# A change to a kernel

A Trainium2 kernel in raw Bass for eight cores. Each change is traced through the code before it is run; then its result is given, and at the end why.

## The inputs

From the reference program:

~~~python
kernel_name = 'mk_conv_preact_d2_conv_nhwc192_r2_f5de6b'
~~~

The reference program's inputs, by name, type and shape, before any split over the cores:

~~~text
x: float32 [16, 32, 32, 96]
L0_conv_Wq: float32 [96, 8, 32]
L0_conv_bq: float32 [8, 32]
L0_conv_Wk: float32 [98, 8, 32]
L0_conv_bk: float32 [8, 32]
L0_conv_Wv: float32 [98, 8, 32]
L0_conv_bv: float32 [8, 32]
L0_conv_Wo: float32 [8, 32, 96]
L0_conv_bo: float32 [96]
L1_conv_A: float32 [96, 96]
L1_conv_Bv: float32 [96]
L1_conv_Cv: float32 [96]
L1_conv_Dv: float32 [96]
L1_conv_res_scale: float32 [1]
~~~

## The kernel

This version passes the check below. Parts that the changes do not touch are left out, as marked.

~~~python
import concourse.bass as bass
from concourse import mybir
from contextlib import ExitStack
def after(eng, semaphore, count):
    if count > 0:
        eng.wait_ge(semaphore, count)
def scan_pieces(chunks, length, groups, ends_first):
    pieces, place, last = [], {}, length - 1
    def piece(name, powers, c0, c1, j, shift, src_j, *needs):
        place[name] = len(pieces)
        pieces.append((powers, c0, c1, j, shift, src_j, max([place[n] + 1 for n in needs], default=0)))
    def inside(c):
        return f"inside{next(n for n, (c0, c1) in enumerate(groups) if c0 <= c < c1)}.{last}"
    def end(c, powers):
        before = inside(0) if c == 1 else f"end{c - 1}"
        piece(f"end{c}", powers, c, c + 1, length - len(powers), 1, last, before, *([inside(c)] if inside(c) in place else []))
    for j in range(1, length):
        for n, (c0, c1) in enumerate(groups):
            if ends_first and (j, n) == (last, len(groups) - 1):
                end(1, [length])
            piece(f"inside{n}.{j}", [1], c0, c1, j, 0, j - 1, *([f"inside{n}.{j - 1}"] if j > 1 else []))
    for c in range(1, chunks):
# ... lines 23 to 31 left out
def pieces_through(pieces, chunk):
    return max(n for n, p in enumerate(pieces) if p[1] <= chunk < p[2]) + 1
def conv_attention_scan(nc, ins, out, shape, heads, depth, groups):
    B, H, W, C = shape
    f32 = mybir.dt.float32
    ALU, ACT, AX = mybir.AluOpType, mybir.ActivationFunctionType, mybir.AxisListType
    P = 128
    N_TOK = H * W
    HP, WP = H + 2, W + 2
    BR, BC = 4, 8
    KR, KC = BR + 2, BC + 2
    NB, NQ, NK, KPAD = W // BC, BR * BC, KR * KC, 64
    STRIPS = H // BR
    SLOTS = B * STRIPS
    HG = heads // 2
    QC = NB * NQ
    CA = C + 3
    NSEQ = H + W + 2
    CHUNK = 4
    CHUNKS = H // CHUNK
    HALF = H // 2
    MEMBERS = C // groups
    NJ = N_TOK // P
    K_ROWS = [[(0, 6), (6, 8), (14, 10), (24, 10)], [(0, 10), (10, 12), (22, 12)]]
    VALUE_BUFS = 3
    V_ROWS, V_PAIRS = [(0, 12), (12, 24), (24, HP)], NB // 2
    V_KEYS = KC * max(r1 - r0 for r0, r1 in V_ROWS)
    WIN_SLOTS = [-1, 0, 3, 7, 8, 10]
    V_SLOTS = [0, 1, 1, 2, 4, 5, 7, 8, 9, 10, 11, 12]
    EPS, SCALE = 1e-5, float(depth) ** -0.5
    PADS = 2
# ... lines 63 to 66 left out
    PLACES = ("early", "mid", "late", "end")
    JOBS = {(-1, n): job for n, job in enumerate([("XT", 0, 0), ("XT", 0, 1), ("G1", 0), ("K", 0, 0, 0), ("K", 0, 0, 1)])}
# ... lines 69 to 73 left out
    ORDER = sorted(JOBS, key=lambda at: (at[0], PLACES.index(at[1]) if at[0] >= 0 else at[1]))
    def drained_by_act(job):
        return job[0] == "XT" or (job[0] == "K" and job[3] == 0)
    def done_at(job):
        return [JOBS[at] for at in ORDER].index(job) + 1
    def drains_to(job):
        return sum(drained_by_act(JOBS[at]) == drained_by_act(job) for at in ORDER[:done_at(job)])
    ctx = ExitStack()
    with ctx:
        def sb(name, dims, dt=f32):
            return ctx.enter_context(nc.sbuf_tensor(name, dims, dt))
        def pb(name, banks=1):
            return ctx.enter_context(nc.psum_tensor(name, [P, 512 * banks], f32))
        def sem(name):
            return ctx.enter_context(nc.semaphore(name))
        fixed_in = sb("fixed_in", [P, P + KPAD])
        ident = fixed_in[:, 0:P]
# ... lines 91 to 105 left out
        POWER = {1: A1, 2: A2, 3: A3, 4: A4}
# ... lines 107 to 109 left out
        by_token = sb("by_token", [P, 2, NJ * C])
# ... lines 111 to 118 left out
        DS = depth + 1
# ... lines 120 to 127 left out
        x1 = sb("x1", [C, 2, N_TOK])
# ... lines 129 to 131 left out
        mean2 = gn2[:, :, 0:1]
        blank = sb("blank", [P, P])
        minus_half = sb("minus_half", [C, 1])
        s_bv = sb("s_bv", [C, 2, 1])
        b_bv = sb("b_bv", [C, 2, 1])
        s_dr = sb("s_dr", [C, 2, 1])
        state = sb("state", [C, 2, CHUNKS, CHUNK, NSEQ])
        gain = sb("gain", [C, 2, 2])
        direct = sb("direct", [C, 2, 2, H])
        weighed_lines = sb("weighed_lines", [C, 2, 2, H])
        c_diag = sb("c_diag", [C, C])
        own = sb("own", [C, 2, N_TOK])
# ... lines 144 to 147 left out
        pt_ps, op_ps, qt_ps, scan_ps, v_ps, job_ps = (pb(n) for n in ("pt_ps", "op_ps", "qt_ps", "scan_ps", "v_ps", "job_ps"))
        SCAN_BANKS = [[scan_ps], [v_ps, score_banks[0], qt_ps, score_banks[1]]]
        OUT_BANKS = [[job_ps, pt_ps], [op_ps, scan_ps]]
        LAST = SLOTS - 1
        def halves(s):
            return (0, 1) if s == LAST else (None,)
        def count(s, g):
            return s + 1 + (g or 0)
        def heads_of(g):
            return slice(0, heads) if g is None else slice(HG * g, HG * g + HG)
        def pairs_of(g):
            return range(HG) if g is None else range(HG // 2 * g, HG // 2 * (g + 1))
        def scores_of(g):
            banks = score_ps[:, :].rearrange("p (r h k) -> p r h k", r=2, k=KPAD)[:, :, 0:HG, 0:NK]
            return banks if g is None else banks[:, g:g + 1]
        def by_bank(ap, g):
            n = 2 if g is None else 1
            return ap.rearrange("p (r h) k -> p r h k", r=n)
        def pt_bank(g):
            return job_ps if g == 1 else pt_ps
        def o_bank(g):
            return op_ps if g is None else score_banks[g]
        def ot_bank(g):
            return qt_ps[:, 2 * QC:4 * QC] if g is None else pt_bank(g)
        def proj_bank(s):
            return v_ps[0:C, 0:QC] if s in (LAST - 2, LAST) else op_ps[0:C, 3 * QC:4 * QC]
        NORM_ROWS = [(0, 2 * BR + 1), (2 * BR + 1, H)]
        BANK_OF = {("XT", 0, 1): score_banks[0], ("K", 0, 0, 1): pt_ps, ("K", 0, 1, 1): scan_ps} | {("K", 1, part, 1): scan_ps for part in range(len(K_ROWS[1]))}
# ... lines 176 to 190 left out
        in_act = [sem("in_act0"), sem("in_act1")]
        scan_mm = [sem("scan_mm0"), sem("scan_mm1")]
        scan_add = [sem("scan_add0"), sem("scan_add1")]
        gain_ready = sem("gain_ready")
        own_ready = [sem("own_ready0"), sem("own_ready1")]
        down_weighed = [sem("down_weighed0"), sem("down_weighed1")]
        down_pool = [sem("down_pool0"), sem("down_pool1")]
        along_weighed, down_dve = sem("along_weighed"), sem("down_dve")
        dr2 = sem("dr2")
        line_terms = [sem("line_terms0"), sem("line_terms1")]
        lines_added = [sem("lines_added0"), sem("lines_added1")]
        last_lines, y_ready = sem("last_lines"), sem("y_ready")
        out_done, out_copied = sem("out_done"), sem("out_copied")
        tiles_done, tiles_copied = sem("tiles_done"), [sem("tiles_copied0"), sem("tiles_copied1")]
        stored = sem("stored")
        power_done, power_made = sem("power_done"), sem("power_made")
# ... lines 207 to 213 left out
        DRIFT_IN, SCAN_IN = 80, 32
# ... lines 215 to 217 left out
        def key_part(i, part, keys):
            r0, n = K_ROWS[i][part]
            return keys.rearrange("p (r w) -> p r w", w=WP)[:, r0:r0 + n, :]
        def key_bank(i, part, bank):
            n = K_ROWS[i][part][1]
            return bank[:, 0:n * WP].rearrange("p (r w) -> p r w", w=WP)
        def value_parts(s):
            i, n = divmod(s, STRIPS)
            parts = [(len(V_ROWS) * i + g, max(r0, BR * n), min(r1, BR * n + KR)) for g, (r0, r1) in enumerate(V_ROWS)]
            return [p for p in parts if p[1] < p[2]]
        def loads_of(s):
            return 16 * sum(2 * len(value_parts(n)) for n in range(s % VALUE_BUFS, s + 1, VALUE_BUFS))
        def groups_at(slot):
            return [g for g in range(len(WIN_SLOTS)) if WIN_SLOTS[g] == slot]
        def pairs_at(slot):
            return [m for m in range(len(V_SLOTS)) if V_SLOTS[m] == slot]
        def drained(job):
            return act_drained if drained_by_act(job) else dve_drained
        def by_head(scores):
            return scores.rearrange("p (h k) -> p h k", k=KPAD)
        def pair_at(j):
            return 2 * (j % 2) + j // 2
        def columns(i, t0, t1):
            return state[:, i].rearrange("c a j n -> c (a j) n")[:, t0:t1, 0:W]
        def rows(i, t0, t1):
            return state[:, i].rearrange("c a j n -> c (a j) n")[:, t0:t1, W:W + H]
        def diagonal(i, k):
            return state[:, i].rearrange("c a j n -> c (a j) n")[:, :, W + H + k]
        DOWN_CHUNKS = [[(0, 4), (4, 8)], [(0, 2), (2, 4), (4, 6)]]
        LAST_CHUNKS = (6, 8)
        LINE_CHUNKS = [(0, 3), (3, 6), (6, 8)]
        TILES = N_TOK // P
        def diagonals(i):
            return state[:, i].rearrange("c a j n -> c n (a j)")[:, W + H:W + H + 2]
        LINES = [slice(0, (W + 1) * (H - 1) + 1, W + 1), slice(W - 1, (W - 1) * H + 1, W - 1)]
        SCAN_GROUPS = [(0, 2), (2, 5), (5, 8)]
        PIECES = [scan_pieces(CHUNKS, CHUNK, [(0, 4), (4, 8)], False), scan_pieces(CHUNKS, CHUNK, SCAN_GROUPS, True)]
        SCAN_FROM = SLOTS - 4
        SCAN_AT = [(SCAN_FROM, 4)] + [(SLOTS - 3, k) for k in range(1, 4)] + [(SLOTS - 2, k) for k in range(4)] + [(LAST, 2)]
        TAIL_PIECES = range(len(SCAN_AT), len(PIECES[0]))
        NORM2_SLOT = STRIPS + 2
        def pieces_at(s, k):
            return [SCAN_AT.index((s, k))] if (s, k) in SCAN_AT else []
        def scan_bank(i, p):
            powers_, c0, c1 = PIECES[i][p][:3]
            bank, n = SCAN_BANKS[i][p % len(SCAN_BANKS[i])], (c1 - c0) * len(powers_)
            return bank[0:C, 0:n * NSEQ].rearrange("c (a j n) -> c a j n", j=len(powers_), n=NSEQ)
        ROUNDS = [[(T1, None, A1)], [(A2, T1, A1), (T2, A1, T1)], [(A3, T1, A2), (A4, T2, A2)]]
        POWER_SLOT = 3
        block = ctx.enter_context(nc.Block())
        def line_part(k, c0, c1):
            first, step = LINES[k].start, LINES[k].step
            return slice(first + step * CHUNK * c0, first + step * (CHUNK * c1 - 1) + 1, step)
        def chunk_rows(c0, c1):
            return slice(W * CHUNK * c0, W * CHUNK * c1)
        def down(i, c0, c1):
            return columns(i, CHUNK * c0, CHUNK * c1)
        def along(i, c0, c1):
            return rows(i, CHUNK * c0, CHUNK * c1).rearrange("c w h -> c h w")
        def by_rows(ap):
            return ap.rearrange("c (h q j) -> c h q j", q=W // NJ, j=NJ)
        def y_half(u):
            n = NJ // 2
            return y_cm[:, :].rearrange("c j (h q) -> c h q j", q=W // NJ)[:, :, :, n * u:n * u + n]
        def half_of(ap, u):
            n = NJ // 2
            return by_rows(ap)[:, :, :, n * u:n * u + n]
        @block.sync
        def _(sp):
            sp.dma_start(ident, ins["constants"][:, 0:P]).then_inc(norm_in, 16)
            half = slice(NJ // 2 * C, NJ * C)
            sp.dma_start(by_token[:, 0, half], x_v[0][:, half]).then_inc(x_halves[1], 16)
            sp.dma_start(weights[:, :, :].rearrange("c k n -> c (k n)"), ins["weights"]).then_inc(weights_in, 16)
            sp.dma_start(xp[C:CA, 0, :], ins["pos_k"]).then_inc(pos_in[0], 16)
            for r in range(2):
                sp.dma_start(wv_rows[:, P * r:P * r + P].rearrange("c (g n) -> c g n", g=2), ins["rows"][:, 0:heads * depth].rearrange("c (g r n) -> c r g n", g=2, r=2)[:, r])\
                    .then_inc(drift_in, 16)
            sp.dma_start(pos, ins["rows"][:, heads * depth:]).then_inc(drift_in, 16)
            for hg in range(2):
                sp.dma_start(wo[2 * depth * hg:2 * depth * (hg + 1)], ins["wo"].rearrange("(r n) (g c) -> n g r c", r=2, g=2)[:, hg]).then_inc(drift_in, 16)
            sp.dma_start(fixed_in[:, P:], ins["constants"][:, P:]).then_inc(mask_in, 16)
            sp.dma_start(vecs[:, :], ins["vectors"]).then_inc(scan_in, 16)
            sp.dma_start(powers[:, A1, :], ins["A"]).then_inc(scan_in, 16)
            sp.dma_start(by_token[:, 1, :], x_v[1]).then_inc(x_loaded, 16)
            sp.dma_start(xp[C:CA, 1, :], ins["pos_k"]).then_inc(pos_in[1], 16)
            def load_values(s):
                after(sp, pv_done, s - VALUE_BUFS + 1)
                for g, r0, r1 in value_parts(s):
                    sp.wait_ge(v_ready, V_PAIRS * (g + 1))
                    n, first = divmod(s, STRIPS)[1], V_ROWS[g % len(V_ROWS)][0]
                    dst, src = KC * (r0 - BR * n), KC * (r0 - first)
                    for e in range(2):
                        sp.dma_start(v_sb[KPAD * e + dst:KPAD * e + dst + KC * (r1 - r0), s % VALUE_BUFS, :, e].rearrange("k b j d -> k b (j d)"),
                                     v_tok[src:src + KC * (r1 - r0), g % 2, :, e].rearrange("k b j d -> k b (j d)")).then_inc(v_loaded[s % VALUE_BUFS], 16)
            sp.wait_ge(values_zeroed, 1)
            sp.wait_ge(ones_made, 1)
            for s in range(SLOTS):
                load_values(s)
            for u in range(2):
                sp.wait_ge(out_copied, u + 1)
                half = slice(NJ // 2 * C * u, NJ // 2 * C * (u + 1))
                sp.dma_start(y_v[0][:, half], by_token[:, 0, half]).then_inc(stored, 16)
            for u in range(2):
                sp.wait_ge(tiles_copied[u], 1)
                n = TILES // 2
                sp.dma_start(y_t[1][:, n * u:n * u + n, :], by_token[:, 1, n * C * u:n * C * (u + 1)].rearrange("p (t c) -> p t c", c=C)).then_inc(stored, 16)
            sp.wait_ge(stored, 16 * 4)
        @block.tensor
        def _(pe):
# ... lines 327 to 342 left out
            def queries(s):
                i, n = divmod(s, STRIPS)
                after(pe, ot_ready, s - 3)
                pe.wait_ge(xp_ready, 2 * i + (1 if n < 2 else 2))
                src = xp_img[i][:, 1 + BR * n:1 + BR * n + BR, 1:W + 1].rearrange("p r (b c) -> p r b c", c=BC)
                for hg in range(2):
                    dst = qt_ps[:, QC * hg:QC * hg + QC].rearrange("p (b r c) -> p r b c", b=NB, c=BC)
                    done = nc.tensor.matmul(dst, wq[:, P * hg:P * hg + P], src, start=True, stop=True)
                done.then_inc(q_done, 1)
# ... lines 352 to 362 left out
            def transposes(s, g=None):
                pe.wait_ge(exped, count(s, g))
                after(pe, pt_ready, s)
                if g == 1:
                    pe.wait_ge(drained(JOBS[ORDER[-1]]), drains_to(JOBS[ORDER[-1]]))
                for j in pairs_of(g):
                    src = probs[:, s % 2, 2 * j:2 * j + 2, :].rearrange("p h k -> p (h k)")
                    done = nc.tensor.transpose(pt_bank(g)[:, P * j:P * j + P], src, ident)
                done.then_inc(transposed, 1)
# ... lines 372 to 384 left out
            def turn(s, g=None):
                pe.wait_ge(o_ready, count(s, g))
                if g is None:
                    after(pe, ot_ready, s)
                    pe.wait_ge(q_ready, min(s + 4, SLOTS))
                for half in range(2) if g is None else [g]:
                    done = nc.tensor.transpose(ot_bank(g)[:, QC * half:QC * half + QC], o_sb[:, s % 2, P * half:P * half + P], ident)
                done.then_inc(turned, 1)
# ... lines 393 to 406 left out
            def group_statistics(bank, stats):
                stats = stats[:, :, :].rearrange("c k n -> c (k n)")
                n = stats.shape[1]
                for m in range(MEMBERS):
                    done = nc.tensor.matmul(bank[0:C, n * m:n * m + n], members[:, m, :], stats, start=True, stop=True)
                return done
# ... lines 413 to 457 left out
            def scan_product(i, p):
                nb = len(SCAN_BANKS[i])
                terms, c0, c1, _, shift, src_j, needs = PIECES[i][p]
                if p == 0:
                    pe.wait_ge(power_made, len(ROUNDS))
                    pe.wait_ge(in_pool[i], 2 - i)
                if i == 0 and p < 2:
                    pe.wait_ge(in_dve[0], p + 1)
                    pe.wait_ge(in_act[0], p + 1)
                if i == 1 and p < 3:
                    pe.wait_ge(in_dve[1], p + 2)
                    pe.wait_ge(in_act[1], p + 1)
                after(pe, scan_add[i], max(needs, p - nb + 1))
                for j, power in enumerate(terms):
                    done = nc.tensor.matmul(scan_bank(i, p)[:, :, j, :], powers[:, POWER[power], :], state[:, i, c0 - shift:c1 - shift, src_j, :],
                                            start=True, stop=True)
                done.then_inc(scan_mm[i], 1)
            def out_transposes(u):
                pe.wait_ge(y_ready, u + 1)
                for j in range(NJ // 2):
                    done = nc.tensor.transpose(OUT_BANKS[0][u][:, C * j:C * j + C], y_cm[:, u * (NJ // 2) + j, :], ident[0:C, 0:C])
                done.then_inc(out_done, 1)
            def tile(t):
                return OUT_BANKS[1][2 * t // TILES][:, C * (t % (TILES // 2)):C * (t % (TILES // 2) + 1)]
            def open_tiles(u):
                nc.tensor.matmul(tile(TILES // 2 * u), blank[:, :], blank[:, 0:C], start=True, stop=False)
            def out_own(t0, t1):
                group = next(n for n, (c0, c1) in enumerate(LINE_CHUNKS) if t1 <= c1)
                pe.wait_ge(lines_added[1], 2 + 2 * min(group + 1, len(LINE_CHUNKS) - 1))
                pe.wait_ge(down_pool[1], next((n + 1 for n, (_, c1) in enumerate(DOWN_CHUNKS[1]) if t1 <= c1), len(DOWN_CHUNKS[1])))
                if t1 == TILES:
                    pe.wait_ge(last_lines, 2)
                for t in range(t0, t1):
                    done = nc.tensor.matmul(tile(t), own[:, 1, P * t:P * t + P], ident[0:C, 0:C], start=False, stop=t % (TILES // 2) == TILES // 2 - 1)
                if t1 % (TILES // 2) == 0:
                    done.then_inc(tiles_done, 1)
            def out_rows(u):
                pe.wait_ge(scan_add[1], len(PIECES[1]))
                for h in range(H // 2 * u, H // 2 * (u + 1)):
                    part = slice(W * (h % CHUNK), W * (h % CHUNK) + W)
                    nc.tensor.matmul(tile(h // CHUNK)[part], rows(1, 0, W)[:, :, h], c_diag[:, :], start=False, stop=False)
            def keep_busy(n, bank):
                for _ in range(n):
                    nc.tensor.matmul(bank[:, 0:P], blank[:, :], blank[:, :], start=True, stop=True)
# ... lines 502 to 586 left out
            scan_product(0, next(rest))
            keep_busy(4, job_ps)
            scan_product(0, next(rest))
            keep_busy(2, job_ps)
            pe.wait_ge(dr_made, 1)
            for p in range(len(PIECES[1])):
                scan_product(1, p)
                if p == 17:
                    out_transposes(0)
            pe.wait_ge(averaged2, 1)
            open_tiles(0)
            pe.wait_ge(scan_add[0], len(PIECES[0]))
            open_tiles(1)
            out_transposes(1)
            out_own(0, 3)
            out_rows(0)
            out_own(3, 4)
            out_rows(1)
            out_own(4, 6)
            out_own(6, TILES)
        @block.scalar
        def _(act):
            def windows(g):
                i, part = divmod(g, len(V_ROWS))
                r0, r1 = V_ROWS[part]
                act.wait_ge(xp_ready, 2 * i + 2)
                after(act, v_done, V_PAIRS * (g - 1))
                first = xp_img[i][:, r0:r1, 0:KC]
                src = bass.AP(tensor=first.tensor, offset=first.offset, ap=[first.ap[0], [BC, NB], [WP, r1 - r0], [1, KC]])
                nc.scalar.activation(xw[:, g % 2, :, 0:KC * (r1 - r0)].rearrange("p b (r w) -> p b r w", w=KC), src, ACT.Copy).then_inc(win_ready, 1)
            def exps(s, g=None):
                act.wait_ge(shifted, count(s, g))
                pr = probs[:, s % 2, heads_of(g), 0:NK]
                nc.scalar.activation(pr, pr, ACT.Exp, scale=SCALE).then_inc(exped, 1)
            def q_copy(s):
                after(act, scored, s - 1)
                act.wait_ge(q_done, s + 1)
                nc.scalar.activation(q_sb[:, s % 2].rearrange("p g q -> p (g q)"), qt_ps[:, 0:2 * QC], ACT.Copy).then_inc(q_ready, 1)
            def v_copy(m):
                g, pair = divmod(m, V_PAIRS)
                n = KC * (V_ROWS[g % len(V_ROWS)][1] - V_ROWS[g % len(V_ROWS)][0])
                readers = [s for s in range(SLOTS) if g - 2 in [part[0] for part in value_parts(s)]]
                for s in readers[-VALUE_BUFS:]:
                    act.wait_ge(v_loaded[s % VALUE_BUFS], loads_of(s))
                act.wait_ge(v_done, m + 1)
                nc.scalar.activation(v_tok[0:n, g % 2, 2 * pair:2 * pair + 2].rearrange("k b e j d -> k (b e j) d")[:, :, 0:depth],
                                     v_ps[0:n, :].rearrange("k (h d) -> k h d", d=depth), ACT.Copy)\
                    .then_inc(v_ready, 1)
            def pt_copy(s, g=None):
                after(act, pv_done, s - 1)
                act.wait_ge(transposed, count(s, g))
                j0, j1 = pairs_of(g)[0], pairs_of(g)[-1] + 1
                nc.scalar.activation(pt_sb[:, s % 2, j0:j1].rearrange("p j b q -> p (j b q)"), pt_bank(g)[:, P * j0:P * j1], ACT.Copy)\
                    .then_inc(pt_ready, 1)
            def ot_copy(s, g=None):
                after(act, projected, s - 1)
                act.wait_ge(turned, count(s, g))
                h0, h1 = (0, 2) if g is None else (g, g + 1)
                nc.scalar.activation(ot_sb[:, s % 2, h0:h1].rearrange("p g q -> p (g q)"), ot_bank(g)[:, QC * h0:QC * h1], ACT.Copy).then_inc(ot_ready, 1)
# ... lines 646 to 658 left out
            def job_slot(s, where):
                job = JOBS.get((s, where), ("none",))
                if job[0] not in ("XT", "K") or not drained_by_act(job):
                    return
                if job == ("XT", 1, 0):
                    act.wait_ge(xp_ready, 2)
                    act.wait_ge(res_ready, 1)
                drain_job(job)
            def scan_inputs(i, t0, t1):
                act.wait_ge(scale2, i + 1)
                tokens = x1[:, i, :].rearrange("c (h w) -> c h w", w=W)
                nc.scalar.activation(rows(i, t0, t1).rearrange("c w h -> c h w"), tokens[:, :, t0:t1], ACT.Identity, bias=b_bv[:, i, :], scale=s_bv[:, i, :])\
                    .then_inc(in_act[i], 1)
            def own_part(i):
                act.wait_ge(gain_ready, 2 * (i + 1))
                nc.scalar.activation(own[:, i, :], x1[:, i, :], ACT.Identity, bias=gain[:, i, 1:2], scale=gain[:, i, 0:1]).then_inc(own_ready[i], 1)
            def weigh_down(i, c0, c1):
                act.wait_ge(scan_add[i], pieces_through(PIECES[i], c1 - 1))
                after(act, down_pool[0], i * len(DOWN_CHUNKS[0]))
                dst = weighed[:, 0, chunk_rows(c0, c1)].rearrange("c (h w) -> c h w", w=W)
                nc.scalar.activation(dst, down(i, c0, c1), ACT.Copy, scale=cvec).then_inc(down_weighed[i], 1)
            def weigh_along(c0, c1):
                act.wait_ge(scan_add[0], pieces_through(PIECES[0], c1 - 1))
                dst = weighed[:, 1, :].rearrange("c (h w) -> c w h", w=W)[:, CHUNK * c0:CHUNK * c1, :]
                nc.scalar.activation(dst, rows(0, CHUNK * c0, CHUNK * c1), ACT.Copy, scale=cvec).then_inc(along_weighed, 1)
            def weigh_lines(i, c0, c1):
                act.wait_ge(scan_add[i], pieces_through(PIECES[i], c1 - 1))
                part = slice(CHUNK * c0, CHUNK * c1)
                nc.scalar.activation(weighed_lines[:, i, :, part], diagonals(i)[:, :, part], ACT.Copy, scale=cvec).then_inc(line_terms[i], 1)
            def out_copy(u):
                act.wait_ge(out_done, u + 1)
                n = NJ // 2 * C
                nc.scalar.activation(by_token[:, 0, u * n:u * n + n], OUT_BANKS[0][u][:, 0:n], ACT.Copy).then_inc(out_copied, 1)
            def tiles_copy():
                act.wait_ge(tiles_done, 2)
                n = TILES // 2 * C
                nc.scalar.activation(by_token[:, 1, n:2 * n], OUT_BANKS[1][1][:, 0:n], ACT.Copy).then_inc(tiles_copied[1], 1)
            half = slice(0, NJ // 2 * C)
            act.dma_start(by_token[:, 0, half], x_v[0][:, half]).then_inc(x_halves[0], 16)
            act.wait_ge(stats1_done, 1)
            drain_job(("XT", 0, 0))
# ... lines 700 to 705 left out
            act.wait_ge(drift_done, 2)
            nc.scalar.activation(drift[:, :], scan_ps[0:2, 0:C], ACT.Copy, scale=-1.0).then_inc(drift_made, 1)
            act.wait_ge(pos_in[0], 16)
            act.wait_ge(borders_zeroed, 1)
# ... lines 710 to 755 left out
            weigh_lines(0, 0, CHUNKS)
            own_part(1)
            weigh_along(*DOWN_CHUNKS[0][1])
            weigh_down(1, *DOWN_CHUNKS[1][0])
            weigh_lines(1, *LINE_CHUNKS[0])
            weigh_down(1, *DOWN_CHUNKS[1][1])
            out_copy(0)
            weigh_down(1, *DOWN_CHUNKS[1][2])
            weigh_lines(1, *LINE_CHUNKS[1])
            out_copy(1)
            tiles_copy()
        @block.vector
        def _(dve):
            def add_mask(s, g=None):
                after(dve, transposed, s - 1)
                dve.wait_ge(scored, s + 1)
                nc.vector.tensor_tensor(by_bank(probs[:, s % 2, heads_of(g), 0:NK], g), scores_of(g), by_bank(mask[:, heads_of(g)], g), ALU.add)\
                    .then_inc(masked, 1)
            def maxima(s, g=None):
                dve.wait_ge(masked, count(s, g))
                after(dve, shifted, s - 1)
                nc.vector.tensor_reduce(mx[:, s % 2, heads_of(g)], probs[:, s % 2, heads_of(g), 0:NK], AX.X, ALU.max).then_inc(maxed, 1)
            def normalize_heads(s, g=None):
                order = "p (h d) -> p h d"
                by_heads = o_bank(g)[:, 0:heads * DS].rearrange(order, d=DS)[:, heads_of(g)]
                dve.wait_ge(pv_done, count(s, g))
                nc.vector.reciprocal(rsum[:, s % 2, heads_of(g)].unsqueeze(2), by_heads[:, :, depth:DS]).then_inc(recipd, 1)
                after(dve, turned, s - 1)
                dve.wait_ge(recipd, count(s, g))
                o_heads = by_heads[:, :, 0:depth]
                nc.vector.tensor_tensor(o_sb[:, s % 2, :].rearrange(order, d=depth)[:, heads_of(g)], o_heads,
                                        rsum[:, s % 2, heads_of(g)].unsqueeze(2).broadcast_to(list(o_heads.shape)), ALU.mult).then_inc(o_ready, 1)
            def add_residual(s):
                i, n = divmod(s, STRIPS)
                if n == 0:
                    dve.wait_ge(res_ready, i + 1)
                dve.wait_ge(projected, s + 1)
                part = slice(BR * W * n, BR * W * (n + 1))
                order = "c (r b k) -> c b r k"
                nc.vector.tensor_tensor(x1[:, i, part].rearrange(order, b=NB, k=BC),
                                        proj_bank(s).rearrange("c (b r k) -> c b r k", b=NB, k=BC),
                                        x_res[:, i, part].rearrange(order, b=NB, k=BC), ALU.add).then_inc(x1_ready, 1)
            def moments2(i, k):
                n = N_TOK // STATS2
                dve.wait_ge(x1_ready, STRIPS * i + (k + 1) * STRIPS // STATS2)
                nc.vector.bn_stats(stats2[:, i, k, :], x1[:, i, n * k:n * k + n]).then_inc(stats2_done, 1)
            def group_moments(gn, bank, parts, averaged, made):
                nc.vector.bn_aggr(gn[:, 0:2], bank[0:C, 0:MEMBERS * parts * 6]).then_inc(averaged[0], 1)
                dve.wait_ge(*averaged)
                nc.vector.tensor_scalar(gn[:, 2:3], gn[:, 1:2], EPS, None, ALU.add).then_inc(made, 1)
            def normalize(i, part):
                r0, r1 = NORM_ROWS[part]
                dve.wait_ge(rstd1, i + 1)
                nc.vector.tensor_scalar(xp_img[i][0:C, 1 + r0:1 + r1, 1:W + 1], x_cm[:, W * r0:W * r1].rearrange("c (h w) -> c h w", w=W),
                                        gn1[:, 0:1], gn1[:, 3:4], ALU.subtract, ALU.mult).then_inc(xp_ready, 1)
            def drain_keys(job):
                _, i, part, hg = job
                bank = BANK_OF.get(job, job_ps)
                dve.wait_ge(job_done, done_at(job))
                r0, n = K_ROWS[i][part]
                dst = k_bd[:, i, hg, :, WP * r0:WP * (r0 + n)]
                nc.vector.tensor_tensor(dst, bank[:, 0:WP * n].unsqueeze(1).broadcast_to([P, 2, WP * n]),
                                        parity[:, :].unsqueeze(2).broadcast_to([P, 2, WP * n]), ALU.mult).then_inc(dve_drained, 1)
            def job_slot(s, where):
                job = JOBS.get((s, where), ("none",))
                if job[0] == "K" and not drained_by_act(job):
                    drain_keys(job)
                elif job[0] in ("G1", "G2"):
                    dve.wait_ge(job_done, done_at(job))
                    gn, parts, made = (gn1, 2, guarded1) if job[0] == "G1" else (gn2[:, job[1], :], STATS2, guarded2)
                    group_moments(gn, job_ps, parts, (dve_drained, drains_to(job)), made)
            def scales(i):
                gn = gn2[:, i, :]
                dve.wait_ge(dr_made, 1)
                dve.wait_ge(rstd2, i + 1)
                nc.vector.tensor_tensor(s_bv[:, i, :], gn[:, 3:4], bvec, ALU.mult)
                nc.vector.scalar_tensor_tensor(b_bv[:, i, :], gn[:, 3:4], minus_b, mean2[:, i, :], ALU.mult, ALU.mult).then_inc(scale2, 1)
            def scan_inputs(i, t0, t1):
                dve.wait_ge(scale2, i + 1)
                tokens = x1[:, i, :].rearrange("c (h w) -> c h w", w=W)
                nc.vector.tensor_scalar(columns(i, t0, t1), tokens[:, t0:t1], mean2[:, i, :], s_bv[:, i, :], ALU.subtract, ALU.mult)\
                    .then_inc(in_dve[i], 1)
            def scan_sum(i, p):
                dve.wait_ge(scan_mm[i], p + 1)
                terms, c0, c1, j = PIECES[i][p][:4]
                dst = state[:, i, c0:c1, j:j + len(terms), :]
                nc.vector.tensor_tensor(dst, dst, scan_bank(i, p), ALU.add).then_inc(scan_add[i], 1)
            def add_down(c0, c1):
                dve.wait_ge(scan_add[1], len(PIECES[1]))
                dve.wait_ge(lines_added[1], 2)
                part = own[:, 1, chunk_rows(c0, c1)].rearrange("c (h w) -> c h w", w=W)
                nc.vector.scalar_tensor_tensor(part, down(1, c0, c1), cvec, part, ALU.mult, ALU.add).then_inc(down_dve, 1)
            def add_lines(c0, c1):
                dve.wait_ge(down_dve, 1)
                for k in range(2):
                    part = own[:, 1, line_part(k, c0, c1)]
                    nc.vector.scalar_tensor_tensor(part, diagonal(1, k)[:, CHUNK * c0:CHUNK * c1], cvec, part, ALU.mult, ALU.add).then_inc(last_lines, 1)
            def tiles_copy():
                dve.wait_ge(tiles_done, 1)
                n = TILES // 2 * C
                nc.vector.tensor_copy(by_token[:, 1, 0:n], OUT_BANKS[1][0][:, 0:n]).then_inc(tiles_copied[0], 1)
            def power_copy(r):
                dve.wait_ge(power_done, r + 1)
                first, n = ROUNDS[r][0][0], len(ROUNDS[r])
                assert [x[0] for x in ROUNDS[r]] == list(range(first, first + n))
                nc.vector.tensor_copy(powers[:, first:first + n, :].rearrange("c k n -> c (k n)"), scan_ps[0:C, 0:C * n]).then_inc(power_made, 1)
            nc.vector.memset(blank[:, :], 0.0).then_inc(blank_zeroed, 1)
            dve.wait_ge(norm_in, 16)
            nc.vector.tensor_reduce(parity[:, :], ident.rearrange("p (a e d) -> p e a d", e=2, d=depth), AX.XY, ALU.add).then_inc(parity_made, 1)
            of_group = ident[0:C, 0:C].rearrange("p (g m) -> p m g", m=MEMBERS).unsqueeze(3)
            nc.vector.tensor_copy(members[:, :, :].rearrange("p m (g k) -> p m g k", k=MEMBERS),
                                  of_group.broadcast_to([C, MEMBERS, groups, MEMBERS])).then_inc(members_made, 1)
            for u, bank in enumerate((job_ps, score_banks[0])):
                dve.wait_ge(job_done, u + 1)
                nc.vector.bn_stats(stats1[:, u, :], bank[0:C, :]).then_inc(stats1_done, 1)
            dve.wait_ge(act_drained, drains_to(("XT", 0, 1)))
            dve.wait_ge(job_done, done_at(("G1", 0)))
# ... lines 873 to 950 left out
                    scan_sum(0, next(rest))
            for p in range(len(PIECES[1])):
                scan_sum(1, p)
            add_down(*LAST_CHUNKS)
            add_lines(*LINE_CHUNKS[-1])
            tiles_copy()
        @block.gpsimd
        def _(pool):
            def shift(s, g=None):
                pool.wait_ge(maxed, count(s, g))
                scores = probs[:, s % 2, heads_of(g), 0:NK]
                nc.gpsimd.tensor_tensor(scores, scores, mx[:, s % 2, heads_of(g)].unsqueeze(2).broadcast_to(list(scores.shape)), ALU.subtract)\
                    .then_inc(shifted, 1)
            def inverse_root(gn, made):
                nc.gpsimd.tensor_tensor(gn[:, 3:4], gn[:, 2:3], minus_half[:, :], ALU.pow).then_inc(made, 1)
            def add_down(i, n):
                part = chunk_rows(*DOWN_CHUNKS[i][n])
                pool.wait_ge(own_ready[i], 1)
                pool.wait_ge(down_weighed[i], n + 1)
                nc.gpsimd.tensor_tensor(own[:, i, part], own[:, i, part], weighed[:, 0, part], ALU.add).then_inc(down_pool[i], 1)
            def scan_inputs(i):
                pool.wait_ge(scale2, i + 1)
                for k, line in enumerate(LINES[:2 - i]):
                    nc.gpsimd.tensor_scalar(diagonal(i, k), x1[:, i, line], mean2[:, i, :], s_bv[:, i, :], ALU.subtract, ALU.mult)\
                        .then_inc(in_pool[i], 1)
            def drift_scale(i):
                pool.wait_ge(rstd2, i + 1)
                pool.wait_ge(dr_made, 1)
                nc.gpsimd.tensor_tensor(s_dr[:, i, :], gn2[:, i, 3:4], drvec, ALU.mult).then_inc(dr2, 1)
            def gains(i):
                pool.wait_ge(dr2, i + 1)
                nc.gpsimd.tensor_scalar(gain[:, i, 0:1], s_dr[:, i, :], 2.0, 1.0, ALU.mult, ALU.add).then_inc(gain_ready, 1)
                nc.gpsimd.tensor_scalar(gain[:, i, 1:2], s_dr[:, i, :], -2.0, mean2[:, i, :], ALU.mult, ALU.mult).then_inc(gain_ready, 1)
            def own_lines(i):
                pool.wait_ge(dr2, i + 1)
                for k, line in enumerate(LINES):
                    nc.gpsimd.tensor_scalar(direct[:, i, k, :], x1[:, i, line], mean2[:, i, :], s_dr[:, i, :], ALU.subtract, ALU.mult)\
                        .then_inc(line_terms[i], 1)
            def add_lines(i, source, c0, c1):
                for k in range(2):
                    part = own[:, i, line_part(k, c0, c1)]
                    nc.gpsimd.tensor_tensor(part, part, source[:, k, CHUNK * c0:CHUNK * c1], ALU.add).then_inc(lines_added[i], 1)
            def finish(u):
                pool.wait_ge(along_weighed, len(DOWN_CHUNKS[0]))
                pool.wait_ge(lines_added[0], 4)
                nc.gpsimd.tensor_tensor(y_half(u), half_of(weighed[:, 1, :], u), half_of(own[:, 0, :], u), ALU.add).then_inc(y_ready, 1)
            def residual(i):
                if i == 1:
                    pool.wait_ge(act_drained, drains_to(("XT", 1, 1)))
                nc.gpsimd.tensor_tensor(x_res[:, i, :], x_cm[:, :], fixed[:, :], ALU.add).then_inc(res_ready, 1)
            nc.gpsimd.memset(minus_half[:, :], -0.5).then_inc(pads_zeroed, 1)
            nc.gpsimd.memset(probs[:, :, :, :], 0.0).then_inc(pads_zeroed, 1)
            nc.gpsimd.memset(xp[0:C, 0, :], 0.0).then_inc(borders_zeroed, 1)
            pool.wait_ge(pads_zeroed, PADS)
            pool.wait_ge(guarded1, 1)
# ... lines 1006 to 1012 left out
            nc.gpsimd.tensor_tensor(fixed[:, :].rearrange("c (h w) -> c h w", w=W), of_columns.broadcast_to([C, H, W]),
                                    of_rows.broadcast_to([C, H, W]), ALU.add).then_inc(fixed_made, 1)
            pool.wait_ge(fixed_made, 1)
            for s in range(1, SLOTS):
# ... lines 1017 to 1025 left out
                if s == LAST:
                    pool.wait_ge(own_ready[0], 1)
                    pool.wait_ge(line_terms[0], 2)
                    add_lines(0, direct[:, 0], 0, CHUNKS)
                if s == NORM2_SLOT + 1:
                    pool.wait_ge(guarded2, 1)
                    inverse_root(gn2[:, 0, :], rstd2)
                    scan_inputs(0)
                    drift_scale(0)
                if s == SCAN_FROM:
                    own_lines(0)
                    gains(0)
            pool.wait_ge(lines_added[0], 2)
            add_down(0, 0)
            pool.wait_ge(guarded2, 2)
            inverse_root(gn2[:, 1, :], rstd2)
            scan_inputs(1)
            drift_scale(1)
            gains(1)
            own_lines(1)
            add_down(0, 1)
            pool.wait_ge(down_pool[0], len(DOWN_CHUNKS[0]))
            pool.wait_ge(line_terms[0], 3)
            add_lines(0, weighed_lines[:, 0], 0, CHUNKS)
            pool.wait_ge(own_ready[1], 1)
            pool.wait_ge(line_terms[1], 2)
            add_lines(1, direct[:, 1], 0, CHUNKS)
            finish(0)
            pool.wait_ge(lines_added[1], 2)
            add_down(1, 0)
            finish(1)
            add_down(1, 1)
            pool.wait_ge(down_pool[1], 2)
            pool.wait_ge(line_terms[1], 3)
            add_lines(1, weighed_lines[:, 1], *LINE_CHUNKS[0])
            add_down(1, 2)
            pool.wait_ge(down_pool[1], 3)
            pool.wait_ge(lines_added[1], 4)
            pool.wait_ge(line_terms[1], 4)
            add_lines(1, weighed_lines[:, 1], *LINE_CHUNKS[1])
CORES, GROUPS = 8, 32
def shape_constants(h, w):
    import numpy as _np
    br, bc, pad = 4, 8, 64
    kr, kc = br + 2, bc + 2
    r, q, a, b = _np.meshgrid(_np.arange(br), _np.arange(bc), _np.arange(kr), _np.arange(kc), indexing="ij")
    near = (a >= r) & (a <= r + 2) & (b >= q) & (b <= q + 2)
    mask = _np.full((br * bc, pad), -1e30)
    mask[:, :kr * kc] = _np.where(near.reshape(br * bc, kr * kc), 0, -1e30)
    rows, cols = _np.meshgrid(_np.arange(-1, h + 1) - (h - 1) / 2, _np.arange(-1, w + 1) - (w - 1) / 2, indexing="ij")
    pos_k = _np.stack([cols, rows, _np.ones_like(rows)])
    pos_q = _np.zeros((2, w + h))
    pos_q[0, :w], pos_q[1, w:] = cols[0, 1:-1], rows[1:-1, 0]
    constants = _np.concatenate([_np.eye(128), _np.tile(mask, (w // bc, 1))], axis=1)
    f = lambda v: _np.ascontiguousarray(v, dtype=_np.float32)
    return {"pos_k": f(pos_k.reshape(3, -1)), "pos_q": f(pos_q), "constants": f(constants)}
def kernel(**inputs):
# ... lines 1083 to 1092 left out
    def rows_of(name, blank):
        weights = given["L0_conv_W" + name].reshape(-1, hd)
        return _np.concatenate([weights, _np.zeros((blank, hd), weights.dtype), given["L0_conv_b" + name].reshape(1, hd)], axis=0)
# ... lines 1096 to 1107 left out
    args = {n.removeprefix("in_"): nc.dram_tensor(n, a.shape, _mybir.dt.from_np(a.dtype), kind="ExternalInput").ap() for n, a in shards[0].items()}
    out = nc.dram_tensor("out_0", (per, h, w, c), _mybir.dt.float32, kind="ExternalOutput").ap()
# ... lines 1110 to 1113 left out
~~~

## The check

Each version is built for the chip and then run in the instruction-level simulator with its race detector on. The run must end, and the outputs must be finite and agree with the reference within bounds. A version can fail by a data race, a semaphore race, a deadlock, NaN or inf, wrong values, a read of memory that it has not written, or a refusal by the build. The simulator fills memory that was never written with NaN and refuses most reads of bytes that still belong to an earlier tile. The race detector takes semaphore waits and drains, with what follows from them, as order. Queue order serves between TensorE's matmuls and transposes, except in the row-tile case below; on another engine it does not order a compute instruction's write after an earlier compute instruction's read, whatever the distance. It also counts as data races, when nothing orders them, two engines on one PSUM bank and 32-partition quadrant, reads included; two matmuls from different row tiles of one tiling mode into one bank and quadrant; and two Pool instructions in which different Q7 cores both read or both write the same 16 partitions, the cores being counted from each operand's start partition. A wait on an engine's compute instruction covers its earlier compute instructions. Most reads of SBUF or PSUM bytes last written under another tensor's name are refused, padding included.

## Change 1, to the kernel above

~~~diff
--- before.py
+++ after.py
@@ -136,8 +136,8 @@
         b_bv = sb("b_bv", [C, 2, 1])
         s_dr = sb("s_dr", [C, 2, 1])
         state = sb("state", [C, 2, CHUNKS, CHUNK, NSEQ])
-        gain = sb("gain", [C, 2, 2])
-        direct = sb("direct", [C, 2, 2, H])
+        gain = sb("gain", [C, 2, 4])
+        direct = sb("direct", [C, 2, H])
         weighed_lines = sb("weighed_lines", [C, 2, 2, H])
         c_diag = sb("c_diag", [C, C])
         own = sb("own", [C, 2, N_TOK])
@@ -191,7 +191,7 @@
         in_act = [sem("in_act0"), sem("in_act1")]
         scan_mm = [sem("scan_mm0"), sem("scan_mm1")]
         scan_add = [sem("scan_add0"), sem("scan_add1")]
-        gain_ready = sem("gain_ready")
+        gain_ready, line_gain_ready = sem("gain_ready"), sem("line_gain_ready")
         own_ready = [sem("own_ready0"), sem("own_ready1")]
         down_weighed = [sem("down_weighed0"), sem("down_weighed1")]
         down_pool = [sem("down_pool0"), sem("down_pool1")]
@@ -200,7 +200,7 @@
         line_terms = [sem("line_terms0"), sem("line_terms1")]
         lines_added = [sem("lines_added0"), sem("lines_added1")]
         last_lines, y_ready = sem("last_lines"), sem("y_ready")
-        out_done, out_copied = sem("out_done"), sem("out_copied")
+        out_done, out_copied = sem("out_done"), [sem("out_copied0"), sem("out_copied1")]
         tiles_done, tiles_copied = sem("tiles_done"), [sem("tiles_copied0"), sem("tiles_copied1")]
         stored = sem("stored")
         power_done, power_made = sem("power_done"), sem("power_made")
@@ -245,7 +245,7 @@
             return state[:, i].rearrange("c a j n -> c (a j) n")[:, :, W + H + k]
         DOWN_CHUNKS = [[(0, 4), (4, 8)], [(0, 2), (2, 4), (4, 6)]]
         LAST_CHUNKS = (6, 8)
-        LINE_CHUNKS = [(0, 3), (3, 6), (6, 8)]
+        LINE_CHUNKS = [(0, 4), (4, 6), (6, 8)]
         TILES = N_TOK // P
         def diagonals(i):
             return state[:, i].rearrange("c a j n -> c n (a j)")[:, W + H:W + H + 2]
@@ -314,7 +314,7 @@
             for s in range(SLOTS):
                 load_values(s)
             for u in range(2):
-                sp.wait_ge(out_copied, u + 1)
+                sp.wait_ge(out_copied[u], 1)
                 half = slice(NJ // 2 * C * u, NJ // 2 * C * (u + 1))
                 sp.dma_start(y_v[0][:, half], by_token[:, 0, half]).then_inc(stored, 16)
             for u in range(2):
@@ -479,23 +479,20 @@
                 done.then_inc(out_done, 1)
             def tile(t):
                 return OUT_BANKS[1][2 * t // TILES][:, C * (t % (TILES // 2)):C * (t % (TILES // 2) + 1)]
-            def open_tiles(u):
-                nc.tensor.matmul(tile(TILES // 2 * u), blank[:, :], blank[:, 0:C], start=True, stop=False)
             def out_own(t0, t1):
                 group = next(n for n, (c0, c1) in enumerate(LINE_CHUNKS) if t1 <= c1)
-                pe.wait_ge(lines_added[1], 2 + 2 * min(group + 1, len(LINE_CHUNKS) - 1))
+                pe.wait_ge(lines_added[1], 2 * min(group + 1, len(LINE_CHUNKS) - 1))
                 pe.wait_ge(down_pool[1], next((n + 1 for n, (_, c1) in enumerate(DOWN_CHUNKS[1]) if t1 <= c1), len(DOWN_CHUNKS[1])))
                 if t1 == TILES:
                     pe.wait_ge(last_lines, 2)
                 for t in range(t0, t1):
-                    done = nc.tensor.matmul(tile(t), own[:, 1, P * t:P * t + P], ident[0:C, 0:C], start=False, stop=t % (TILES // 2) == TILES // 2 - 1)
-                if t1 % (TILES // 2) == 0:
-                    done.then_inc(tiles_done, 1)
+                    nc.tensor.matmul(tile(t), own[:, 1, P * t:P * t + P], ident[0:C, 0:C], start=t % (TILES // 2) == 0, stop=False, is_transpose=True)
             def out_rows(u):
                 pe.wait_ge(scan_add[1], len(PIECES[1]))
                 for h in range(H // 2 * u, H // 2 * (u + 1)):
                     part = slice(W * (h % CHUNK), W * (h % CHUNK) + W)
-                    nc.tensor.matmul(tile(h // CHUNK)[part], rows(1, 0, W)[:, :, h], c_diag[:, :], start=False, stop=False)
+                    done = nc.tensor.matmul(tile(h // CHUNK)[part], rows(1, 0, W)[:, :, h], c_diag[:, :], start=False, stop=h >= H // 2 * (u + 1) - CHUNK)
+                done.then_inc(tiles_done, 1)
             def keep_busy(n, bank):
                 for _ in range(n):
                     nc.tensor.matmul(bank[:, 0:P], blank[:, :], blank[:, :], start=True, stop=True)
@@ -587,23 +584,20 @@
             scan_product(0, next(rest))
             keep_busy(4, job_ps)
             scan_product(0, next(rest))
-            keep_busy(2, job_ps)
+            keep_busy(1, job_ps)
             pe.wait_ge(dr_made, 1)
             for p in range(len(PIECES[1])):
                 scan_product(1, p)
-                if p == 17:
+                if p == len(PIECES[1]) - 3:
                     out_transposes(0)
             pe.wait_ge(averaged2, 1)
-            open_tiles(0)
+            out_own(*LINE_CHUNKS[0])
+            out_rows(0)
             pe.wait_ge(scan_add[0], len(PIECES[0]))
-            open_tiles(1)
+            out_own(*LINE_CHUNKS[1])
+            out_own(*LINE_CHUNKS[2])
+            out_rows(1)
             out_transposes(1)
-            out_own(0, 3)
-            out_rows(0)
-            out_own(3, 4)
-            out_rows(1)
-            out_own(4, 6)
-            out_own(6, TILES)
         @block.scalar
         def _(act):
             def windows(g):
@@ -669,6 +663,11 @@
                 tokens = x1[:, i, :].rearrange("c (h w) -> c h w", w=W)
                 nc.scalar.activation(rows(i, t0, t1).rearrange("c w h -> c h w"), tokens[:, :, t0:t1], ACT.Identity, bias=b_bv[:, i, :], scale=s_bv[:, i, :])\
                     .then_inc(in_act[i], 1)
+            def own_lines():
+                act.wait_ge(line_gain_ready, 2)
+                act.wait_ge(own_ready[1], 1)
+                for line in LINES:
+                    nc.scalar.activation(own[:, 1, line], x1[:, 1, line], ACT.Identity, bias=gain[:, 1, 3:4], scale=gain[:, 1, 2:3]).then_inc(own_ready[1], 1)
             def own_part(i):
                 act.wait_ge(gain_ready, 2 * (i + 1))
                 nc.scalar.activation(own[:, i, :], x1[:, i, :], ACT.Identity, bias=gain[:, i, 1:2], scale=gain[:, i, 0:1]).then_inc(own_ready[i], 1)
@@ -688,7 +687,7 @@
             def out_copy(u):
                 act.wait_ge(out_done, u + 1)
                 n = NJ // 2 * C
-                nc.scalar.activation(by_token[:, 0, u * n:u * n + n], OUT_BANKS[0][u][:, 0:n], ACT.Copy).then_inc(out_copied, 1)
+                nc.scalar.activation(by_token[:, 0, u * n:u * n + n], OUT_BANKS[0][u][:, 0:n], ACT.Copy).then_inc(out_copied[u], 1)
             def tiles_copy():
                 act.wait_ge(tiles_done, 2)
                 n = TILES // 2 * C
@@ -756,13 +755,13 @@
             weigh_lines(0, 0, CHUNKS)
             own_part(1)
             weigh_along(*DOWN_CHUNKS[0][1])
+            own_lines()
             weigh_down(1, *DOWN_CHUNKS[1][0])
             weigh_lines(1, *LINE_CHUNKS[0])
             weigh_down(1, *DOWN_CHUNKS[1][1])
-            out_copy(0)
             weigh_down(1, *DOWN_CHUNKS[1][2])
             weigh_lines(1, *LINE_CHUNKS[1])
-            out_copy(1)
+            out_copy(0)
             tiles_copy()
         @block.vector
         def _(dve):
@@ -842,7 +841,7 @@
                 nc.vector.tensor_tensor(dst, dst, scan_bank(i, p), ALU.add).then_inc(scan_add[i], 1)
             def add_down(c0, c1):
                 dve.wait_ge(scan_add[1], len(PIECES[1]))
-                dve.wait_ge(lines_added[1], 2)
+                dve.wait_ge(own_ready[1], 3)
                 part = own[:, 1, chunk_rows(c0, c1)].rearrange("c (h w) -> c h w", w=W)
                 nc.vector.scalar_tensor_tensor(part, down(1, c0, c1), cvec, part, ALU.mult, ALU.add).then_inc(down_dve, 1)
             def add_lines(c0, c1):
@@ -854,6 +853,14 @@
                 dve.wait_ge(tiles_done, 1)
                 n = TILES // 2 * C
                 nc.vector.tensor_copy(by_token[:, 1, 0:n], OUT_BANKS[1][0][:, 0:n]).then_inc(tiles_copied[0], 1)
+            def out_copy(u):
+                dve.wait_ge(out_done, u + 1)
+                n = NJ // 2 * C
+                nc.vector.tensor_copy(by_token[:, 0, u * n:u * n + n], OUT_BANKS[0][u][:, 0:n]).then_inc(out_copied[u], 1)
+            def line_gains():
+                dve.wait_ge(dr2, 2)
+                nc.vector.tensor_scalar(gain[:, 1, 2:3], s_dr[:, 1, :], 3.0, 1.0, ALU.mult, ALU.add).then_inc(line_gain_ready, 1)
+                nc.vector.scalar_tensor_tensor(gain[:, 1, 3:4], s_dr[:, 1, :], -3.0, mean2[:, 1, :], ALU.mult, ALU.mult).then_inc(line_gain_ready, 1)
             def power_copy(r):
                 dve.wait_ge(power_done, r + 1)
                 first, n = ROUNDS[r][0][0], len(ROUNDS[r])
@@ -951,9 +958,12 @@
                     scan_sum(0, next(rest))
             for p in range(len(PIECES[1])):
                 scan_sum(1, p)
+                if p == 1:
+                    line_gains()
             add_down(*LAST_CHUNKS)
             add_lines(*LINE_CHUNKS[-1])
             tiles_copy()
+            out_copy(1)
         @block.gpsimd
         def _(pool):
             def shift(s, g=None):
@@ -965,7 +975,7 @@
                 nc.gpsimd.tensor_tensor(gn[:, 3:4], gn[:, 2:3], minus_half[:, :], ALU.pow).then_inc(made, 1)
             def add_down(i, n):
                 part = chunk_rows(*DOWN_CHUNKS[i][n])
-                pool.wait_ge(own_ready[i], 1)
+                pool.wait_ge(own_ready[i], 1 if i == 0 else 3)
                 pool.wait_ge(down_weighed[i], n + 1)
                 nc.gpsimd.tensor_tensor(own[:, i, part], own[:, i, part], weighed[:, 0, part], ALU.add).then_inc(down_pool[i], 1)
             def scan_inputs(i):
@@ -981,11 +991,10 @@
                 pool.wait_ge(dr2, i + 1)
                 nc.gpsimd.tensor_scalar(gain[:, i, 0:1], s_dr[:, i, :], 2.0, 1.0, ALU.mult, ALU.add).then_inc(gain_ready, 1)
                 nc.gpsimd.tensor_scalar(gain[:, i, 1:2], s_dr[:, i, :], -2.0, mean2[:, i, :], ALU.mult, ALU.mult).then_inc(gain_ready, 1)
-            def own_lines(i):
-                pool.wait_ge(dr2, i + 1)
+            def own_lines():
+                pool.wait_ge(dr2, 1)
                 for k, line in enumerate(LINES):
-                    nc.gpsimd.tensor_scalar(direct[:, i, k, :], x1[:, i, line], mean2[:, i, :], s_dr[:, i, :], ALU.subtract, ALU.mult)\
-                        .then_inc(line_terms[i], 1)
+                    nc.gpsimd.tensor_scalar(direct[:, k, :], x1[:, 0, line], mean2[:, 0, :], s_dr[:, 0, :], ALU.subtract, ALU.mult).then_inc(line_terms[0], 1)
             def add_lines(i, source, c0, c1):
                 for k in range(2):
                     part = own[:, i, line_part(k, c0, c1)]
@@ -1026,14 +1035,14 @@
                 if s == LAST:
                     pool.wait_ge(own_ready[0], 1)
                     pool.wait_ge(line_terms[0], 2)
-                    add_lines(0, direct[:, 0], 0, CHUNKS)
+                    add_lines(0, direct, 0, CHUNKS)
                 if s == NORM2_SLOT + 1:
                     pool.wait_ge(guarded2, 1)
                     inverse_root(gn2[:, 0, :], rstd2)
                     scan_inputs(0)
                     drift_scale(0)
                 if s == SCAN_FROM:
-                    own_lines(0)
+                    own_lines()
                     gains(0)
             pool.wait_ge(lines_added[0], 2)
             add_down(0, 0)
@@ -1042,27 +1051,21 @@
             scan_inputs(1)
             drift_scale(1)
             gains(1)
-            own_lines(1)
             add_down(0, 1)
             pool.wait_ge(down_pool[0], len(DOWN_CHUNKS[0]))
             pool.wait_ge(line_terms[0], 3)
             add_lines(0, weighed_lines[:, 0], 0, CHUNKS)
-            pool.wait_ge(own_ready[1], 1)
-            pool.wait_ge(line_terms[1], 2)
-            add_lines(1, direct[:, 1], 0, CHUNKS)
             finish(0)
-            pool.wait_ge(lines_added[1], 2)
             add_down(1, 0)
-            finish(1)
             add_down(1, 1)
             pool.wait_ge(down_pool[1], 2)
-            pool.wait_ge(line_terms[1], 3)
+            pool.wait_ge(line_terms[1], 1)
             add_lines(1, weighed_lines[:, 1], *LINE_CHUNKS[0])
             add_down(1, 2)
             pool.wait_ge(down_pool[1], 3)
-            pool.wait_ge(lines_added[1], 4)
-            pool.wait_ge(line_terms[1], 4)
+            pool.wait_ge(line_terms[1], 2)
             add_lines(1, weighed_lines[:, 1], *LINE_CHUNKS[1])
+            finish(1)
 CORES, GROUPS = 8, 32
 def shape_constants(h, w):
     import numpy as _np
~~~

### Trace

**Step 1. The hunks in order.**
- `gain` becomes [C, 2, 4] and `direct` becomes [C, 2, H].
- `line_gain_ready` is new, and `out_copied` becomes two semaphores.
- `LINE_CHUNKS` becomes (0,4), (4,6), (6,8).
- SP waits on `out_copied[u]` at 1.
- PE: `open_tiles` goes. `out_own` uses `is_transpose=True` with `start` at t = 0 and 4. `out_rows` carries the stops and `tiles_done`. The final order is rewritten, with one `keep_busy` matmul fewer.
- ACT: `own_lines` is new, `out_copy(1)` leaves and `out_copy(0)` moves.
- DVE: `line_gains` runs after piece 1, `out_copy(1)` comes last, and `add_down` waits for `own_ready[1]` at 3.
- Pool: `own_lines` serves image 0 only, the direct add for image 1 goes, `finish(1)` goes last, and the waits change.

**Step 2. Sizes and new names.** `LAST_CHUNKS = (6, 8)` gives CHUNKS = 8, so H = 32. The layouts match W = 32, N_TOK = 1024, TILES = 8 and NJ = 8, so one tile is four rows, or one chunk. Per partition `gain` grows from 16 to 32 bytes, and `direct` shrinks from 512 to 256. Two semaphores are added. `direct` is indexed `source[:, k, 0:32]` on a 3-D tensor, and its writer `direct[:, k, :]` matches the 32 elements of `x1[:, 0, line]`. Nothing overflows.

**Step 3. Is the arithmetic on the lines kept?** The old value was x(1+2s) - 2s·mean, then (x - mean)s was added, giving x(1+3s) - 3s·mean. The new one has `gain[:, 1, 2:3]` = 3s+1 and `gain[:, 1, 3:4]` = (s·-3)·mean, used as scale and bias. The lines 0, 33, … and 31, 62, … would meet only where column = 31 - column, which no integer satisfies, so no element gets both. The values are equal up to rounding.

**Step 4. `line_gains` on DVE.** It reads `s_dr[:, 1]` after `dve.wait_ge(dr2, 2)`; both increments are Pool's, and the second is `drift_scale(1)`. `mean2[:, 1]` comes from DVE's own `bn_aggr`, followed by `dve.wait_ge(*averaged)` in `group_moments`. The scalars are immediates, and both [C,1] inputs start at partition 0. Pool writes columns 0 and 1 of `gain`, DVE columns 2 and 3. No bytes are shared.

**Step 5. Can that wait stop DVE for ever?** It stands after `scan_sum(1, 1)`. Pool reaches `drift_scale(1)` after `add_down(0, 0)`, `guarded2` at 2 and `scan_inputs(1)`. `add_down(0, 0)` needs scan 0 pieces, which DVE sums before the image 1 loop, and `scale2` at 2 is needed by the inputs of scan 1 anyway. Nothing on that path needs image 1's piece 2 or later. Part of ACT's order is left out, but `own_part(1)` already waited for `gain_ready` at 4, later in Pool's order than `drift_scale(1)`. No cycle is visible.

**Step 6. ACT `own_lines`.** `act.wait_ge(own_ready[1], 1)` can be met only by `own_part(1)`, as the other two increments follow on ACT. This orders the overwrite. `line_gain_ready` at 2 covers both gains. `own_ready[1]` then reaches 3, which Pool's `add_down(1, n)` and DVE's `add_down` require. Removed with the direct add were `own_ready[1]` at 1, `line_terms[1]` at 2 and `lines_added[1]` at 2; their purpose was to order that read-modify-write, and the wait for 3 takes their place.

**Step 7. Pool's tail.** `add_down(1, 0)` and `(1, 1)` cover chunks 0–3. `down_pool[1]` at 2 then orders `add_lines` over (0,4). `line_terms[1]` is now raised only by ACT's two `weigh_lines(1, …)`, so 1 and 2 are the right counts. `add_down(1, 2)` covers 4–5, `down_pool[1]` at 3 follows, and `add_lines` takes (4,6). The dropped wait for `lines_added[1]` at 4 ordered adds on the same bytes; those adds are gone. DVE handles 6–7, with `down_dve` before its lines. `finish(1)` reads `weighed[:, 1]` later than before, but only `weigh_along` for image 0 writes that half. Closed.

**Step 8. PE's reads of `own`.** `out_own(0, 4)`: group 0, `lines_added[1]` at 2·min(1,2) = 2, `down_pool[1]` at 2. `out_own(4, 6)`: 4 and 3. `out_own(6, 8)`: 2·min(3,2) = 4, 3, and `last_lines` at 2. ACT's writes precede through Pool's and DVE's waits at 3. Every chunk has its final writer covered.

**Step 9. Written bits without `open_tiles`.** Tile 0 is written with `start=True` on 128 partitions: the bank's bits clear and columns 0:C are set. Tiles 1–3 use `start=False` on clear bits, so they overwrite and set. Does a transpose leave bits for `out_rows` to add onto? The Trainium skill's PSUM page says 1- and 2-byte transposes never accumulate and left no bits on their outputs, while an fp32 transpose did set them. `own` is built by `sb` with f32 and the banks are f32, so the safe case applies. Then h = 0 adds 32 partitions of tile 0, h = 7 adds partitions 96–127 of tile 1, and h = 15 the same of tile 3. Bank `scan_ps` repeats this from t = 4. The operands [C,128] and `ident[0:C, 0:C]` have the shape that `nc.tensor.transpose` gets in `out_transposes`.

**Step 10. Stops.** For u = 0, `stop` holds for h = 12..15: tile 3, one per quadrant, so each quadrant of the bank closes after its last accumulation. `tiles_done` rides on h = 15 and then h = 31. The TensorE page has matmuls complete in order, so the copies see finished banks. How the builder treats `is_transpose` with `start=False` is unprinted; the skill does not say.

**Step 11. Banks.** `op_ps` is first overwritten after `averaged2`, as `open_tiles(0)` was; `scan_ps` after `scan_add[0]` is full, as `open_tiles(1)` was. `pt_ps` is written later than before, and `job_ps` is outside `SCAN_BANKS`. DVE reads `op_ps` while PE is in `scan_ps` or `pt_ps`; DVE's `out_copy(1)` reads `pt_ps` while ACT is on `job_ps` or `scan_ps`. No bank is shared at once.

**Step 12. Tail progress.** `out_transposes(0)` sits before the last two scan products and waits for `finish(0)`, which needs `weigh_along`, placed before ACT's `own_lines`, and `lines_added[0]` at 4; neither needs scan 1. `last_lines` precedes DVE's `tiles_copy`. `out_transposes(1)` waits for `finish(1)`, Pool's last instruction, which needs nothing from PE after the scan. `by_token[:, 0]` half 1 is rewritten by DVE after `out_done` at 2, which follows PE's reads of the loaded x. SP's two waits have one writer each.

**Step 13. Weighing.** `c_diag`'s writer is left out, though `out_rows` keeps its full scan wait. The riskiest new access is `out_rows` accumulating onto fp32 transpose output; it rests on the f32 type and on `start=t % (TILES // 2) == 0`. No fault was found, so the forecast is a pass, with some doubt about how the transpose flags are handled.

Verdict before the run: it passes the check (chance of passing: 84 in 100).

### Result

The version passed the check.

## Why change 1 passed

A near version failed with a semaphore race:

~~~text
SemaphoreRace: DVE (I-2196) increments semaphore 163:out_copied from 1 to 2 and is not ordered after SP (I-142)'s wait for it >= 1, which can be met by Activation (I-1793) (incremented it to 1) and also by this update: on hardware the wait may pass after either.
~~~

From that version to this one:

~~~diff
--- before.py
+++ after.py
@@ -201,5 +201,5 @@
         lines_added = [sem("lines_added0"), sem("lines_added1")]
         last_lines, y_ready = sem("last_lines"), sem("y_ready")
-        out_done, out_copied = sem("out_done"), sem("out_copied")
+        out_done, out_copied = sem("out_done"), [sem("out_copied0"), sem("out_copied1")]
         tiles_done, tiles_copied = sem("tiles_done"), [sem("tiles_copied0"), sem("tiles_copied1")]
         stored = sem("stored")
@@ -315,5 +315,5 @@
                 load_values(s)
             for u in range(2):
-                sp.wait_ge(out_copied, u + 1)
+                sp.wait_ge(out_copied[u], 1)
                 half = slice(NJ // 2 * C * u, NJ // 2 * C * (u + 1))
                 sp.dma_start(y_v[0][:, half], by_token[:, 0, half]).then_inc(stored, 16)
@@ -688,5 +688,5 @@
                 act.wait_ge(out_done, u + 1)
                 n = NJ // 2 * C
-                nc.scalar.activation(by_token[:, 0, u * n:u * n + n], OUT_BANKS[0][u][:, 0:n], ACT.Copy).then_inc(out_copied, 1)
+                nc.scalar.activation(by_token[:, 0, u * n:u * n + n], OUT_BANKS[0][u][:, 0:n], ACT.Copy).then_inc(out_copied[u], 1)
             def tiles_copy():
                 act.wait_ge(tiles_done, 2)
@@ -857,5 +857,5 @@
                 dve.wait_ge(out_done, u + 1)
                 n = NJ // 2 * C
-                nc.vector.tensor_copy(by_token[:, 0, u * n:u * n + n], OUT_BANKS[0][u][:, 0:n]).then_inc(out_copied, 1)
+                nc.vector.tensor_copy(by_token[:, 0, u * n:u * n + n], OUT_BANKS[0][u][:, 0:n]).then_inc(out_copied[u], 1)
             def line_gains():
                 dve.wait_ge(dr2, 2)
~~~

The place that could most easily have broken is the hand-over of `by_token[:, 0]` to SP. The change splits the two copies between engines: `out_copy(0)` stays on ACT, and `out_copy(1)` becomes DVE's last instruction. With one shared `out_copied`, nothing orders DVE's increment after SP's first wait or after ACT's increment.

The near version's run shows this. DVE's increment from 1 to 2 "is not ordered after SP (I-142)'s wait for it >= 1", a wait that either engine's increment can meet. If DVE's came first, SP would store half 0, which ACT might not have copied yet. That rule is the message's.

In this version `out_copied` is `[sem("out_copied0"), sem("out_copied1")]`. The copies end in `.then_inc(out_copied[u], 1)`, and SP waits with `sp.wait_ge(out_copied[u], 1)`. Each semaphore has one increment from one engine, so each wait has one possible source. In the kernel before the change, both increments came from ACT in queue order.

The other risk is `out_rows` adding onto tiles that `out_own` now writes as transposes. These are f32, and by the Trainium skill's PSUM page an fp32 transpose set the written bits. `start=t % (TILES // 2) == 0` clears each bank once, before its first tile.

The trace in hindsight. Step 12 closed the place where the near version fails, with "SP's two waits have one writer each", but gave it one clause and never said that one shared counter would race. Step 13 rightly named the other risk, `out_rows` accumulating onto fp32 transpose output.

The pass settles, for the simulator, step 10's doubt about `is_transpose` with `start=False`; the chip was not run.

Steps 5 and 11 rest partly on left-out ACT and PE lines.

Step 7 is loose on the dropped wait for `lines_added[1]` at 4. Of the four adds it counted, only the two direct ones are gone, and the wait for 2 had already ordered them. The other two remain, now over (0,4), and touch other rows than the adds over (4,6), so they need no order between them.

To carry over. When one of two copies that raise a shared semaphore moves to another engine, check whether a wait for the lower count can now be met by either increment. A semaphore per copy, each with one writer, closes that.
